# A change to a kernel

A Trainium2 kernel in raw Bass. Each change is traced through the code before it is run; then its result is given, and at the end why.

## The kernel

This version passes the check below. Parts that the changes do not touch are left out, as marked.

~~~python
import math
from contextlib import ExitStack
import concourse.bass as bass
from concourse import mybir
from concourse.alu_op_type import AluOpType as ALU
ACT = mybir.ActivationFunctionType
F32 = mybir.dt.float32
F32R = mybir.dt.float32r
F16 = mybir.dt.float16
BF16 = mybir.dt.bfloat16
AX_X = mybir.AxisListType.X
P = 128
NH = 16
HD = 32
# ... lines 15 to 30 left out
def at(x):
    if isinstance(x, Looped):
        assert x.offset >= 0
        return x.register * x.rate + x.offset
    assert x > 0 or isinstance(x, int)
    return x
def xattn_layer(nc, a, out):
    B, S, H = a["x"].shape
    KC = H // P
    F = a["w1"].shape[1]
    FC = F // P
    GB = 2
    NG = B // GB
# ... lines 44 to 47 left out
    assert S == P and NH * HD == H and KC == 4 and NG >= 4 and NM >= 2
    with ExitStack() as top:
# ... lines 50 to 65 left out
        WK, WQ, WV, WO = range(4)
# ... lines 67 to 101 left out
        slot_splits = {
            (-1, 2): pieces(SELF, WK), (-1, 3): pieces(SELF, WQ), (-1, 6): pieces(SELF, WV),
            (0, 3): pieces(SELF, WO),
            (NG - 1, 0): pieces(CROSS, WK), (NG - 1, 1): pieces(CROSS, WQ, FRONT),
            (NG - 1, 2): pieces(CROSS, WQ, BACK),
            (NG - 1, 4): pieces(CROSS, WV, FRONT), (NG - 1, 5): pieces(CROSS, WV, BACK),
            (NG, 5): pieces(CROSS, WO),
            (2 * NG - 1, 5): pieces(UP, 0, FRONT), (2 * NG - 1, 6): pieces(UP, 0, BACK),
# ... lines 110 to 146 left out
                    engine.wait_ge(w_hi_done, piece_no((st, u, c)))
                    if st in (SELF, CROSS) and u == WO:
                        engine.wait_ge(row_done, st + 1)
                    engine.tensor_tensor(wt[LOW_AT[st]][:, u, c], raw(st, u, c), hi_t[:, u, c], ALU.subtract
                                         ).then_inc(w_lo_pool if pool else w_lo_done, 1)
        x_in = [sem(f"x_in{b}") for b in range(GB)]
        enc_in = [sem(f"enc_in{b}") for b in range(GB)]
        mask_in = [sem(f"mask_in{b}") for b in range(GB)]
# ... lines 155 to 161 stand in the diff
        def attention(st):
            def buf(name, shape, dt=F32):
                return sb(f"a_{name}", shape, dt, st)
            x_t = buf("x_t", [P, GB, H])
            xn = buf("xn", [P, GB, H])
            enc_t = buf("enc_t", [P, GB, H])
            res_t = buf("res_t", [P, GB, H])
            y_t = buf("y_t", [P, GB, H])
# ... lines 170 to 187 left out
            ps_t = ps("a_ps_t", [P, HQ, P], F32, st)
            ps_c = ps("a_ps_c", [P, KC, P], F32, st)
            ps_q = ps("a_ps_q", [P, KC, P], F32, st)
            ps_v = [x[:].rearrange("p c t -> p (c t)") for x in (ps_c, ps_q)]
            ps_r = ps_v[1]
            ps_o = ps("a_ps_o", [P, KC, P], F32, st)
            gN = 2 * NG
            def crosses(g):
# ... lines 196 to 203 stand in the diff
                if leads(g):
                    k = (g - gN) * GB + b
                    return mlp_xT[:, h, :, k * P:(k + 1) * P]
                return xT[:, h, :, b * P:(b + 1) * P]
            def weights(g, h):
                return wt[0 if h == HI else LOW_AT[crosses(g)]]
            def lag(g, n, by):
                return (g, n - by) if n >= by else (g - 1, n - by + NS)
            def slot_no(g, n):
                return g * NS + n + 1
            def run(engine, slot):
# ... lines 215 to 220 left out
                with engine.Fori(0, NG - 4) as i:
# ... lines 222 to 224 left out
                for g in (NG - 2, NG - 1, NG, NG + 1):
                    for n in range(NS):
                        slot(g, n, True, True, True)
                with engine.Fori(0, NG - 4) as i:
                    g = Looped(i, 1, NG + 2)
                    for n in range(NS):
                        slot(g, n, True, True, True)
                for n in range(NS):
                    slot(gN - 2, n, True, True, True)
                for n in range(NS):
                    slot(gN - 1, n, True, True, False)
                for n in range(NS):
                    slot(gN, n, False, True, False)
            def split_here(g, n):
                return slot_splits.get((g, n), []) if isinstance(g, int) else []
            def known(g, least):
                return not isinstance(g, int) or g >= least
            with nc.Block() as block:
                @block.sync
                def _(sp):
                    def row(g, b):
                        r = (g - gN if leads(g) else g - NG if crosses(g) else g) * GB + b
                        return r if isinstance(r, int) else bass.ds(at(r), 1)
                    def load_x(g, b):
                        if known(g, 1):
                            sp.wait_ge(s["xn_done"], at(g * GB - GB + b + 1))
                        src = x2_dram if leads(g) else x1_dram if crosses(g) else a["x"]
                        sp.dma_start(x_t[:, b], src[row(g, b)]).then_inc(x_in[b], 16)
                    def load_enc(g, b):
                        if known(g, NG + 1):
                            sp.wait_ge(s["encT_done"], at((g - NG) * GB - GB + b + 1))
                        sp.dma_start(enc_t[:, b], a["ctx"][row(g, b)]).then_inc(enc_in[b], 16)
                    def load_mask(g, b):
                        if known(g, 1):
                            sp.wait_ge(s["mask_ready"], at(2 * ((g - 1) * GB + b + 1)))
                        src = a["mask_cross"][row(g, b), 0] if crosses(g) else a["mask_self"][0, 0]
                        sp.dma_start(m_raw[:, b], src).then_inc(mask_in[b], 16)
                    def load_res(g, b):
                        if known(g, 1):
                            sp.wait_ge(s["y_done"], at((g - 1) * GB + b + 1))
                        src = x1_dram if crosses(g) else a["x"]
                        sp.dma_start(res_t[:, b], src[row(g, b)]).then_inc(res_in[b], 16)
                    def store(g, b):
                        sp.wait_ge(s["y_done"], at(g * GB + b + 1))
                        dst = x2_dram if crosses(g) else x1_dram
                        sp.dma_start(dst[row(g, b)], y_t[:, b]).then_inc(stored[b], 16)
                    def weight_piece(g, n):
                        if not isinstance(g, int):
# ... lines 273 to 277 left out
                        if g in (NG + 1, gN - 1):
                            if g == NG + 1 and n == 0:
                                sp.wait_ge(s["o_done"], NG * GB)
                                load_params(sp, UP)
                            load_raw(sp, UP, *divmod((g == gN - 1) * NS + n, KC))
                        if g == gN and n < 3:
                            done, count = (("k_done", KC), ("q_done", KC), ("v_done", GB))[n]
                            sp.wait_ge(s[done], gN * count)
# ... lines 286 to 292 stand in the diff
                            load_norm(sp, CROSS if g == NG - 2 else UP)
# ... lines 294 to 300 stand in the diff
                            load_enc(g + 1, 0)
                            load_enc(g + 1, 1)
                        if n == 3 and cur and nxt:
                            load_mask(g + 1, 0)
                            load_mask(g + 1, 1)
                        if n in (2, 5) and prev:
                            store(g - 1, n // 5)
                        if n in (4, 6) and cur:
# ... lines 309 to 325 left out
                def _(pe):
                    def scores(g, b):
                        pe.wait_ge(s["k_copied"], at((g + 1) * KC))
                        pe.wait_ge(s["q_copied"], at((g + 1) * KC))
                        if b > 0 or known(g, 1):
                            pe.wait_ge(s["masked"], at((g * GB + b) * KC))
                        cols = slice(b * P, (b + 1) * P)
                        for c in range(KC):
                            for j in range(HQ):
                                r = slice(HD * j, HD * (j + 1))
                                last = nc.tensor.matmul(ps_s[:, j, c], q_t[r, c, cols], k_t[r, c, cols],
                                                        start=True, stop=True)
                        last.then_inc(s["sc_done"], 1)
                    def transpose_probs(g, n):
                        pe.wait_ge(s["normal"], at(slot_no(g, n)))
                        if n >= 1 or known(g, 1):
                            pe.wait_ge(s["pT_copied"], at(slot_no(*lag(g, n, 1))))
                        for j in range(HQ):
                            last = nc.tensor.transpose(ps_t[:, j], p_s[:, n % 2, j], ident[:])
                        last.then_inc(s["pt_done"], 1)
                    def weigh_values(g, n):
                        b, c = divmod(n, KC)
                        pe.wait_ge(s["pT_copied"], at(slot_no(g, n)))
                        if c == 0:
                            pe.wait_ge(s["v_copied"], at(g * GB + b + 1))
                            if b > 0 or known(g, 1):
                                pe.wait_ge(s["cTl_done"], at(g * GB + b))
                        for j in range(HQ):
                            h = HQ * c + j
                            last = nc.tensor.matmul(ps_o[HD * j:HD * (j + 1), c], v_t[:, b, HD * h:HD * (h + 1)],
                                                    pT[:, n % 2, j], start=True, stop=True)
                        last.then_inc(s["pv_done"], 1)
                    def columns(g, unit, xt, c, done):
                        k = 0
                        for hw, hx in PASSES:
                            for kc in range(KC):
                                last = nc.tensor.matmul((ps_c if unit == WK else ps_q)[:, 0:GB],
# ... lines 363 to 365 left out
                        last.then_inc(s[done], 1)
                    def rows(g, unit, half, bank, lhs, done):
                        steps = [(hx, hw, kc) for hx, hw in PASSES for kc in range(KC)]
                        n = len(steps) // 2
                        for k in range(half * n, half * n + n):
                            hx, hw, kc = steps[k]
                            last = nc.tensor.matmul(bank, lhs(hx, kc), weights(g, hw)[:, unit, kc],
                                                    start=(k == 0), stop=(k == 2 * n - 1))
                        if half == 1:
                            last.then_inc(s[done], 1)
                    def keys(g, c):
                        if c == 0:
                            pe.wait_ge(s["xTl_done"], at((g + 1) * GB))
                            if crosses(g):
                                pe.wait_ge(s["encTl_done"], at((g - NG + 1) * GB))
                            if opens(g):
                                wait_split(pe, crosses(g), WK)
                        if c > 0:
                            pe.wait_ge(s["k_copied"], at(g * KC + c))
                        columns(g, WK, encT if crosses(g) else xT, c, "k_done")
                    def queries(g, c):
                        if c == 0 and opens(g):
                            wait_split(pe, crosses(g), WQ)
                        if c > 0:
                            pe.wait_ge(s["q_copied"], at(g * KC + c))
                        elif known(g, 2):
                            pe.wait_ge(s["y_copied"], at((g - 1) * GB))
                        elif known(g, 1):
                            pe.wait_ge(s["v_copied"], at(g * GB))
                        columns(g, WQ, xT, c, "q_done")
                    def values(g, b, half):
# ... lines 397 to 402 stand in the diff
                                pe.wait_ge(s["q_copied"], at((g + 1) * KC))
                            if b == 0 and opens(g):
                                pe.wait_ge(row_ready, 1 + crosses(g))
                                wait_split(pe, crosses(g), WV)
                        kv_t = encT if crosses(g) else xT
                        rows(g, WV, half, ps_v[b], lambda h, kc: kv_t[:, h, kc, b * P:(b + 1) * P], "v_done")
                    def outputs(g, b, half, cur):
                        if half == 0:
                            pe.wait_ge(s["cTl_done"], at(g * GB + b + 1))
                            if b == 0:
                                if cur:
                                    pe.wait_ge(s["q_copied"], at((g + 2) * KC))
                                else:
                                    pe.wait_ge(s["y_copied"], at(g * GB))
                            elif cur:
                                pe.wait_ge(s["v_copied"], at((g + 2) * GB))
                            else:
                                pe.wait_ge(s["y_copied"], at(g * GB + 1))
                            if b == 0 and opens(g):
                                wait_split(pe, crosses(g), WO)
                        rows(g, WO, half, ps_r, lambda h, kc: cT[:, b, h, kc], "o_done")
                    def flip(src, b, done):
                        for kc in range(KC):
                            last = nc.tensor.transpose(ps_c[:, kc], src[:, b, kc * P:(kc + 1) * P], ident[:])
# ... lines 427 to 442 stand in the diff
                            outputs(g - 1, n // 3, 0, cur)
                        if n in (1, 2) and cur:
                            values(g, n - 1, 0)
                        if n >= 4 and nxt:
# ... lines 447 to 452 stand in the diff
                            values(g, n - 1, 1)
                        if n == 3 and prev:
                            outputs(g - 1, 1, 1, cur)
                        if n >= 4 and nxt:
                            queries(g + 1, n - 4)
                        if cur if n >= 2 else prev:
# ... lines 459 to 474 stand in the diff
                        pe.wait_ge(raw_in[st % 2][WO], arrived(st))
                        pe.wait_ge(cv_ready, st + 1)
                        for c in range(KC):
                            last = nc.tensor.matmul(ps_c[:].rearrange("p c t -> p (c t)"), cv[:, c],
                                                    raw(st, WO, c), start=(c == 0), stop=(c == KC - 1))
                        last.then_inc(row_done, 1)
                    pe.wait_ge(s_const, CONSTANTS)
                    run(pe, slot)
                @block.scalar
                def _(act):
                    def copy_probs(g, n):
                        act.wait_ge(s["pt_done"], at(slot_no(g, n)))
                        if n >= 2 or known(g, 1):
                            act.wait_ge(s["pv_done"], at(slot_no(*lag(g, n, 2))))
                        nc.scalar.copy(pT[:, n % 2], ps_t[:]).then_inc(s["pT_copied"], 1)
                    def exponent(g, n):
                        act.wait_ge(s["masked"], at(slot_no(g, n)))
                        if n >= 2 or known(g, 1):
                            act.wait_ge(s["pt_done"], at(slot_no(*lag(g, n, 2))))
                            act.wait_ge(s["inverted"], at(slot_no(*lag(g, n, 2))))
                        for j in range(HQ):
                            last = nc.scalar.activation(p_s[:, n % 2, j], t_s[:, n % 2, j], ACT.Exp, scale=-1.0,
                                                        bias=mx[:, n % 2, j:j + 1],
                                                        accum_out=sums[:, n % 2, j:j + 1])
                        last.then_inc(s["exp_done"], 1)
                    def copy_cols(g, c, unit, dst_t, done, copied):
                        act.wait_ge(s[done], at(g * KC + c + 1))
                        if known(g, 1):
                            act.wait_ge(s["sc_done"], at(g * GB))
                        if c == 0 and opens(g):
                            act.wait_ge(par_in[crosses(g)], par_loads(crosses(g)))
                        nc.scalar.activation(dst_t[:, c], (ps_c if unit == WK else ps_q)[:, 0:GB].rearrange("p b t -> p (b t)"), ACT.Identity,
                                             bias=bias_cols[:, crosses(g), KC * unit + c:KC * unit + c + 1]
                                             ).then_inc(s[copied], 1)
                    def copy_values(g, b):
                        act.wait_ge(s["v_done"], at(g * GB + b + 1))
                        if known(g, 1):
                            act.wait_ge(s["pv_done"], at(slot_no(g - 1, KC * b + KC - 1)))
                        nc.scalar.copy(v_t[:, b], ps_v[b]).then_inc(s["v_copied"], 1)
                    def output_row(g, b):
                        act.wait_ge(s["o_done"], at(g * GB + b + 1))
                        if known(g, 1):
# ... lines 517 to 523 left out
                    def flip_x(g, b):
                        free = [("q_done", g * KC)] if known(g, 1) else []
                        if leads(g):
                            free = [("sc_done", gN * GB)]
                        elif known(g, 1) and not crosses(g - 1):
                            free.append(("v_done", (g - 1) * GB + b + 1))
                        high_flip(x_cols(g, HI, b), "xT_done", g * GB + b + 1, free, "xTh_done")
                    def flip_enc(g, b):
                        free = [("k_done", g * KC), ("v_done", (g - 1) * GB + b + 1)] if known(g, NG + 1) else []
                        high_flip(encT[:, HI, :, b * P:(b + 1) * P], "encT_done", (g - NG) * GB + b + 1, free,
                                  "encTh_done")
                    def high_context(g, b):
                        act.wait_ge(s["pv_done"], at(slot_no(g, KC * b + KC - 1)))
                        if known(g, 1):
                            act.wait_ge(s["o_done"], at((g - 1) * GB + b + 1))
                        nc.scalar.copy(cT[:, b, HI], ps_o[:]).then_inc(s["cTh_done"], 1)
                    def slot(g, n, cur, prev, nxt):
                        if cur if n >= 3 else prev:
                            copy_probs(*lag(g, n, 3))
                        if cur if n >= 1 else prev:
                            exponent(*lag(g, n, 1))
                        if n >= 4 and nxt:
                            copy_cols(g + 1, n - 4, WK, k_t, "k_done", "k_copied")
                        if n == 2 and prev:
                            high_context(g - 1, 1)
                        if n == 6 and cur:
# ... lines 550 to 555 stand in the diff
                            copy_values(g, n - 1)
                        if n >= 4 and nxt:
# ... lines 558 to 571 stand in the diff
                                done, count = (("k_done", KC), ("q_done", KC), ("v_done", GB), ("o_done", GB))[u]
                                act.wait_ge(s[done], st * NG * count)
                            high_weights(act, [(st, u, c)], wt[0])
                    act.wait_ge(s_const, CONSTANTS)
                    run(act, slot)
                @block.vector
                def _(dve):
                    def scale_scores(g, n):
                        b, c = divmod(n, KC)
                        dve.wait_ge(s["sc_done"], at(g * GB + b + 1))
                        if c == 0:
                            dve.wait_ge(s["mask_ready"], at(2 * (g * GB + b + 1)))
                        nc.vector.tensor_tensor(ps_s[:, :, c], ps_s[:, :, c],
                                                m_mul[:, b].unsqueeze(1).to_broadcast([P, HQ, P]),
# ... lines 586 to 592 stand in the diff
                                out=t_s[:, n % 2, j], in0=ps_s[:, j, c], in1=m_add[:, b], scale=-1.0,
                                scalar=LEAST, op0=ALU.add, op1=ALU.min, accum_out=mx[:, n % 2, j:j + 1])
                        last.then_inc(s["masked"], 1)
                    def invert_sums(g, n):
                        dve.wait_ge(s["exp_done"], at(slot_no(g, n)))
                        if n >= 2 or known(g, 1):
                            dve.wait_ge(s["normal"], at(slot_no(*lag(g, n, 2))))
                        nc.vector.reciprocal(rcp[:, n % 2], sums[:, n % 2]).then_inc(s["inverted"], 1)
# ... lines 601 to 603 left out
                    def flip_x(g, b):
                        low_flip(x_cols(g, HI, b), x_cols(g, LO, b), "xTh_done", g * GB + b + 1, "xTl_done", ps_c)
                    def flip_enc(g, b):
                        cols = slice(b * P, (b + 1) * P)
                        low_flip(encT[:, HI, :, cols], encT[:, LO, :, cols], "encTh_done", (g - NG) * GB + b + 1,
                                 "encTl_done", ps_c)
                    def low_context(g, b):
                        low_flip(cT[:, b, HI], cT[:, b, LO], "cTh_done", g * GB + b + 1, "cTl_done", ps_o)
                    def statistics(g, b):
                        dve.wait_ge(x_in[b], at(16 * (g + 1)))
                        nc.vector.bn_stats(stat[:, b], x_t[:, b]).then_inc(s["stats_done"], 1)
                    def moments(g, b):
                        nc.vector.bn_aggr(mv[:, b], stat[:, b]).then_inc(s["aggr_done"], 1)
                    def centre(g, b):
                        k = g * GB + b + 1
                        dve.wait_ge(s["aggr_done"], at(k))
                        if known(g, 1):
                            dve.wait_ge(s["xT_done"], at(k - GB))
                        if isinstance(g, int) and g in (0, NG, gN) and b == 0:
                            dve.wait_ge(norm_in, 32 * (1 + g // NG))
                        nc.vector.scalar_tensor_tensor(
                            out=xn[:, b], in0=x_t[:, b], scalar=mv[:, b, 0:1], in1=norm_row[:, 0],
                            op0=ALU.subtract, op1=ALU.mult).then_inc(s["centred"], 1)
                    def norm(g, b):
                        k = g * GB + b + 1
                        dve.wait_ge(s["centred"], at(k))
                        dve.wait_ge(s["rstd_done"], at(k))
                        nc.vector.scalar_tensor_tensor(
# ... lines 632 to 680 stand in the diff
                            dve.wait_ge(row_done, 1)
                        for c in range(KC):
                            k = KC * WV + c
                            last = nc.vector.tensor_scalar(cv[:, c], ones[:].to_broadcast([P, P]),
                                                           bias_cols[:, st, k:k + 1], None, ALU.mult)
                        last.then_inc(cv_ready, 1)
                    def add_row(st):
                        dve.wait_ge(row_done, st + 1)
                        nc.vector.tensor_tensor(bias_row[:, st], ps_v[0],
                                                bias_row[:, st], ALU.add).then_inc(row_ready, 1)
                    def split_weights(g, n):
                        if not isinstance(g, int):
                            return
                        if opens(g) and n == 0:
                            spread_value_bias(int(crosses(g)))
                        low_weights(nc.vector, split_here(g, n), wt[0], False)
                    for b in range(GB):
                        statistics(0, b)
                    for b in range(GB):
                        dve.wait_ge(s["stats_done"], b + 1)
                        moments(0, b)
                    for b in range(GB):
                        centre(0, b)
                    for b in range(GB):
                        norm(0, b)
# ... lines 706 to 708 left out
                def _(pool):
                    def root(g, b):
                        pool.wait_ge(s["aggr_done"], at(g * GB + b + 1))
                        nc.gpsimd.tensor_tensor(rstd[:, b], mv[:, b, 1:2], eps_t[:], ALU.add
                                                ).then_inc(s["eps_added"], 1)
                        pool.wait_ge(s["eps_added"], at(g * GB + b + 1))
                        nc.gpsimd.tensor_tensor(rstd[:, b], rstd[:, b], neg_half[:], ALU.pow
                                                ).then_inc(s["rstd_done"], 1)
                    def prepare_mask(g, b):
                        k = 2 * (g * GB + b)
                        pool.wait_ge(mask_in[b], at(16 * (g + 1)))
                        if known(g, 1):
                            pool.wait_ge(s["masked"], at(slot_no(g - 1, KC * b + KC - 1)))
# ... lines 722 to 725 left out
                    def normalise(g, n):
                        pool.wait_ge(s["inverted"], at(slot_no(g, n)))
                        nc.gpsimd.tensor_tensor(p_s[:, n % 2], p_s[:, n % 2],
                                                rcp[:, n % 2].unsqueeze(2).to_broadcast([P, HQ, P]),
                                                ALU.mult).then_inc(s["normal"], 1)
                    def output_row(g, b):
                        k = g * GB + b + 1
                        pool.wait_ge(s["y_copied"], at(k))
                        pool.wait_ge(s["res_ready"], at(k))
                        nc.gpsimd.tensor_tensor(y_t[:, b], y_t[:, b], res_t[:, b],
                                                ALU.add).then_inc(s["y_done"], 1)
                    def residual(g, b):
                        pool.wait_ge(res_in[b], at(16 * (g + 1)))
                        if b == 0 and opens(g):
                            pool.wait_ge(row_ready, 1 + crosses(g))
# ... lines 741 to 755 stand in the diff
                        if n == 6 and cur:
                            residual(g, 0)
                        if n == 0 and prev:
                            residual(g - 1, 1)
                    nc.gpsimd.memset(eps_t[:], EPS).then_inc(s_const, 1)
                    nc.gpsimd.memset(neg_half[:], -0.5).then_inc(s_const, 1)
                    nc.gpsimd.memset(ident[:], 0.0).then_inc(s_const, 1)
                    nc.gpsimd.memset(ones[:], 1.0).then_inc(s_const, 1)
# ... lines 764 to 767 left out
                    root(0, 0)
                    root(0, 1)
# ... lines 770 to 776 left out
        def mlp(st, x_src, dst):
# ... lines 778 to 794 left out
            def known(g, least):
                return not isinstance(g, int) or g >= least
# ... lines 797 to 802 left out
            def split_here(j):
                part = step_splits.get(j, [])
                return part, (down_hi if part and part[0][0] == DOWN else wt[0])
            def row(g, b):
                r = g * MB + b
                return r if isinstance(r, int) else bass.ds(at(r), 1)
            with nc.Block() as block:
                @block.sync
                def _(sp):
                    def load_x(g, b):
                        if b >= 2 or known(g, 2):
                            sp.wait_ge(m["m_xn_done"], at((g - 1) * MB + b - 1))
                        sp.dma_start(x_t[:, b % 2], x_src[row(g, b)]).then_inc(m_x_in[b], 16)
                    def load_res(g, b):
                        if known(g, 1):
# ... lines 818 to 822 left out
                    def steps(g, prev, nxt):
                        if prev:
# ... lines 825 to 831 left out
                        if nxt:
                            for b in range(MB):
                                load_x(g + 1, b)
                        if not prev:
                            for b in range(GB):
                                sp.wait_ge(stored[b], 16 * 2 * NG)
                    for b in range(GB):
                        sp.wait_ge(stored[b], 16 * (NG + 2 * MB // GB))
# ... lines 840 to 845 left out
                def _(pe):
                    def up(g, j):
                        if j == 0 and known(g, 1):
                            pe.wait_ge(m["m_xTl_done"], at(g * MB))
                        if j % KC == 0 and not known(g, 1):
                            wait_split(pe, UP, j // KC)
                        if j >= 2 or known(g, 1):
                            pe.wait_ge(m["gelu_done"], at(g * FC + j - 1))
                        k = 0
                        for hw, hx in PASSES:
                            for kc in range(KC):
                                last = nc.tensor.matmul(
# ... lines 858 to 860 left out
                        last.then_inc(m["h_done"], 1)
                    def down(g, j, b):
                        if b == 0:
                            pe.wait_ge(m["gl_done"], at(g * FC + j + 1))
                            if j % KC == 0 and not known(g, 1):
                                wait_split(pe, DOWN, j // KC)
                        if j == 0 and known(g, 1):
                            pe.wait_ge(m["m_y_done"], at((g - 1) * MB + b + 1))
                        for x, (hg, hw) in enumerate(PASSES):
                            last = nc.tensor.matmul(ps_y[b][:], g_r[:, j % 2, hg, b * P:(b + 1) * P],
                                                    w2[hw][:, j // KC, j % KC],
                                                    start=(j == 0 and x == 0), stop=(j == FC - 1 and x == 2))
                        if b == MB - 1 or j == FC - 1:
                            last.then_inc(m["down_done"], 1)
                    def flip(g, b):
                        pe.wait_ge(m["m_xn_done"], at((g - 1) * MB + b + 1))
                        if b >= 2 or known(g, 2):
                            pe.wait_ge(m["m_xTl_done"], at((g - 1) * MB + b - 1))
                        for kc in range(KC):
                            last = nc.tensor.transpose(ps_x[b % 2][:, kc], xn[:, b, kc * P:(kc + 1) * P], ident[:])
                        last.then_inc(m["m_xT_done"], 1)
                    def steps(g, prev, nxt):
                        for j in range(FC):
# ... lines 884 to 887 left out
                            if j >= FC - 2 and nxt:
                                flip(g + 1, j - FC + 2)
                        for b in range(MB):
                            down(g, FC - 2, b)
                            if b == 1 and nxt:
                                flip(g + 1, 2)
                        for b in range(MB):
                            if b == 1 and nxt:
# ... lines 896 to 899 left out
                def _(act):
                    def gelu(g, j):
                        act.wait_ge(m["h_done"], at(g * FC + j + 1))
                        if j >= 2 or known(g, 1):
# ... lines 904 to 910 left out
                    def high(g, j):
# ... lines 912 to 914 left out
                        elif known(g, 1):
                            act.wait_ge(m["down_done"], at(g * (FC + MB - 1) - (MB if j == 0 else 0)))
                        nc.scalar.copy(g_r[:, j % 2, HI], g_t[:, j % 2]).then_inc(m["gh_done"], 1)
                    def steps(g, prev, nxt):
                        for j in range(FC):
                            gelu(g, j)
                            high(g, j)
                            if not prev:
                                high_weights(act, *split_here(j))
                        if nxt:
# ... lines 925 to 928 left out
                def _(dve):
# ... lines 930 to 940 left out
                    def statistics(g, b):
                        dve.wait_ge(m_x_in[b], at(16 * g))
                        nc.vector.bn_stats(stat[:, b], x_t[:, b % 2]).then_inc(m["m_stats_done"], 1)
                    def norm(g, b):
                        k = (g - 1) * MB + b + 1
                        nc.vector.bn_aggr(mv[:, b], stat[:, b]).then_inc(m["m_aggr_done"], 1)
                        dve.wait_ge(m["m_aggr_done"], at(k))
                        if known(g, 2):
                            dve.wait_ge(m["m_xT_done"], at(k - MB))
                        nc.vector.scalar_tensor_tensor(
                            out=xn[:, b], in0=x_t[:, b % 2], scalar=mv[:, b, 0:1], in1=norm_row[:, 0],
                            op0=ALU.subtract, op1=ALU.mult).then_inc(m["m_centred"], 1)
                        dve.wait_ge(m["m_centred"], at(k))
                        dve.wait_ge(m["m_rstd_done"], at(k))
                        nc.vector.scalar_tensor_tensor(
                            out=xn[:, b], in0=xn[:, b], scalar=rstd[:, b], in1=norm_row[:, 1],
                            op0=ALU.mult, op1=ALU.add).then_inc(m["m_xn_done"], 1)
# ... lines 958 to 962 left out
                    def steps(g, prev, nxt):
                        for j in range(FC):
                            b = j - 4
                            norms = nxt and 0 <= b < MB
                            if norms:
                                statistics(g + 1, b)
                            low(g, j, g * MB + b + 1 if norms else None)
                            if norms:
                                norm(g + 1, b)
                            if not prev:
                                low_weights(nc.vector, *split_here(j), False)
                        if nxt:
# ... lines 975 to 980 left out
                def _(pool):
                    def root(g, b):
                        pool.wait_ge(m["m_aggr_done"], at((g - 1) * MB + b + 1))
                        nc.gpsimd.tensor_tensor(rstd[:, b], mv[:, b, 1:2], eps_t[:], ALU.add
                                                ).then_inc(m["m_eps_added"], 1)
                        pool.wait_ge(m["m_eps_added"], at((g - 1) * MB + b + 1))
                        nc.gpsimd.tensor_tensor(rstd[:, b], rstd[:, b], neg_half[:], ALU.pow
                                                ).then_inc(m["m_rstd_done"], 1)
# ... lines 989 to 992 left out
                    def steps(g, prev, nxt):
                        for j in range(FC):
                            if 8 <= j < 8 + MB:
                                residual(g, j - 8)
                            if nxt and 0 <= j - 4 < MB:
                                root(g + 1, j - 4)
                            if not prev:
# ... lines 1000 to 1026 left out
~~~

## The check

Each version is built for the chip and then run in the instruction-level simulator with its race detector on. The run must end, and the outputs must be finite and agree with the reference within bounds. A version can fail by a data race, a semaphore race, a deadlock, NaN or inf, wrong values, a read of memory that it has not written, or a refusal by the build. The simulator fills memory that was never written with NaN and refuses most reads of bytes that still belong to an earlier tile. The race detector takes semaphore waits and drains, with what follows from them, as order. Queue order serves between TensorE's matmuls and transposes, except in the row-tile case below; on another engine it does not order a compute instruction's write after an earlier compute instruction's read, whatever the distance. It also counts as data races, when nothing orders them, two engines on one PSUM bank and 32-partition quadrant, reads included; two matmuls from different row tiles of one tiling mode into one bank and quadrant; and two Pool instructions in which different Q7 cores both read or both write the same 16 partitions, the cores being counted from each operand's start partition. A wait on an engine's compute instruction covers its earlier compute instructions. Most reads of SBUF or PSUM bytes last written under another tensor's name are refused, padding included.

## Change 1, to the kernel above

~~~diff
--- before.py
+++ after.py
@@ -155,7 +155,7 @@
         res_in = [sem(f"res_in{b}") for b in range(GB)]
         stored = [sem(f"stored{b}") for b in range(GB)]
         names = ("sc_done pt_done pv_done k_done q_done v_done o_done xT_done encT_done cT_done exp_done pT_copied "
-                 "k_copied q_copied v_copied xTh_done encTh_done cTh_done scaled masked  inverted normal "
+                 "k_copied q_copied v_copied xTh_done encTh_done cTh_done scaled mask_begun masked  inverted normal "
                  "y_copied xTl_done encTl_done cTl_done stats_done aggr_done "
                  "rstd_done xn_done centred eps_added y_done mask_ready res_ready")
         s = {name: sem(name) for name in names.split()}
@@ -196,8 +196,19 @@
                 return (g.offset if isinstance(g, Looped) else g) >= NG
             def leads(g):
                 return isinstance(g, int) and g >= gN
-            def norms_next(g, cur, nxt):
-                return (cur and nxt) or leads(g + 1 if isinstance(g, int) else 0)
+            def norms_ahead(g):
+                return not isinstance(g, int) or g + 2 <= gN + 1
+            def flips(g, n, nxt, last):
+                if not nxt:
+                    at_end = {(gN - 1, 4): (gN, 0), (gN - 1, 5): (gN, 1), (gN, 0): (gN + 1, 0), (gN, 1): (gN + 1, 1)}
+                    return [("x", *at_end[g, n])] if last and (g, n) in at_end else []
+                if not crosses(g + 1):
+                    return [("x", g + 1, n - 2)] if last and n in (2, 3) else []
+                if opens(g + 1):
+                    return [("x", g + 1, n - 2), ("enc", g + 1, n - 2)] if last and n in (2, 3) else []
+                if last:
+                    return [("enc", g + 1, 0)] if n == 2 else []
+                return {0: [("x", g + 1, 0)], 2: [("x", g + 1, 1)], 3: [("enc", g + 1, 1)]}.get(n, [])
             def opens(g):
                 return isinstance(g, int) and g in (0, NG)
             def x_cols(g, h, b):
@@ -286,7 +297,7 @@
                             for c in range(KC):
                                 load_raw(sp, DOWN, n, c)
                     def slot(g, n, cur, prev, nxt):
-                        if n == 3 and isinstance(g, int) and g in (NG - 2, gN - 2):
+                        if n == 0 and isinstance(g, int) and g in (NG - 2, gN - 2):
                             for b in range(GB):
                                 sp.wait_ge(stored[b], 16 * (NG - 4 if g == NG - 2 else NG + 3))
                             sp.wait_ge(s["xn_done"], (g + 2) * GB)
@@ -294,7 +305,7 @@
                         if n == 0 and isinstance(g, int) and g == NG + 1:
                             for b in range(GB):
                                 sp.wait_ge(stored[b], 16 * NG)
-                        if n == 3 and (nxt or leads(g + 2 if isinstance(g, int) else 0) and g < gN):
+                        if n == (0 if g != -1 else 2) and norms_ahead(g):
                             load_x(g + 2, 0)
                             load_x(g + 2, 1)
                         if n == 0 and cur and nxt and crosses(g + 1):
@@ -397,6 +408,8 @@
                         if half == 0:
                             if b == 0:
                                 pe.wait_ge(s["k_copied"], at((g + 1) * KC))
+                                if crosses(g) and not (isinstance(g, int) and g == gN - 1):
+                                    pe.wait_ge(s["xTl_done"], at((g + 1) * GB + 1))
                             elif known(g, 1):
                                 pe.wait_ge(s["y_copied"], at((g - 1) * GB + 1))
                             else:
@@ -427,16 +440,27 @@
                         last.then_inc(s[done], 1)
                     def flip_x(g, b):
                         pe.wait_ge(s["xn_done"], at(g * GB + b + 1))
-                        if b == 1 and crosses(g) and not leads(g):
-                            pe.wait_ge(s["encTl_done"], at((g - NG) * GB + b))
-                        elif b == 1 or leads(g) and g > gN:
+                        if b == 1 and opens(g) and crosses(g):
+                            pe.wait_ge(s["encTl_done"], 1)
+                        elif b == 1:
                             pe.wait_ge(s["xTl_done"], at(g * GB + b))
+                        elif leads(g) and g > gN:
+                            pe.wait_ge(s["xTl_done"], g * GB)
+                        elif leads(g) or known(g, 1) and not crosses(g - 1):
+                            pe.wait_ge(s["v_copied"], at((g - 1) * GB + 1))
                         elif known(g, 1):
+                            pe.wait_ge(s["k_copied"], at(g * KC))
+                        if b == 1 and known(g, 1) and crosses(g - 1) and not leads(g):
                             pe.wait_ge(s["v_copied"], at((g - 1) * GB + 1))
                         flip(xn, b, "xT_done")
                     def flip_enc(g, b):
                         pe.wait_ge(enc_in[b], at(16 * (g - NG + 1)))
-                        pe.wait_ge(s["xTl_done"], at(g * GB + b + 1))
+                        if opens(g):
+                            pe.wait_ge(s["xTl_done"], g * GB + b + 1)
+                        elif b == 0:
+                            pe.wait_ge(s["xTl_done"], at(g * GB + GB))
+                        else:
+                            pe.wait_ge(s["encTl_done"], at((g - NG) * GB + b))
                         flip(enc_t, b, "encT_done")
                     def slot(g, n, cur, prev, nxt):
                         if n in (0, 3) and prev:
@@ -447,6 +471,8 @@
                             keys(g + 1, n - 4)
                         if cur if n >= 3 else prev:
                             weigh_values(*lag(g, n, 3))
+                        for what, k, b in flips(g, n, nxt, False):
+                            (flip_x if what == "x" else flip_enc)(k, b)
                         if n == 0 and prev:
                             outputs(g - 1, 0, 1, cur)
                         if n in (1, 2) and cur:
@@ -459,16 +485,12 @@
                             transpose_probs(*lag(g, n, 2))
                         if n == 0 and opens(g):
                             bias_products(g)
-                        if n in (2, 3) and nxt:
-                            flip_x(g + 1, n - 2)
-                            if crosses(g + 1):
-                                flip_enc(g + 1, n - 2)
+                        for what, k, b in flips(g, n, nxt, True):
+                            (flip_x if what == "x" else flip_enc)(k, b)
                         if n == 3 and cur:
                             scores(g, 1)
                         if n == 7 and nxt:
                             scores(g + 1, 0)
-                        if n in (0, 1, 4, 5) and leads(g):
-                            flip_x(g + n // 4, n % 4)
                     def bias_products(g):
                         st = int(crosses(g))
                         pe.wait_ge(s["k_copied"], (g + 1) * KC)
@@ -550,6 +572,8 @@
                             high_context(g, 0)
                         if cur or prev:
                             split_weights(g, n)
+                        for what, k, b in flips(g, n, nxt, False):
+                            (flip_x if what == "x" else flip_enc)(k, b)
                         if n in (0, 3) and prev:
                             output_row(g - 1, n // 3)
                         if n in (1, 2) and cur:
@@ -558,14 +582,10 @@
                             copy_cols(g + 1, n - 4, WQ, q_t, "q_done", "q_copied")
                         if not (cur or prev) and n < 4:
                             split_weights(g, n)
-                        if n in (2, 3) and nxt:
-                            flip_x(g + 1, n - 2)
-                            if crosses(g + 1):
-                                flip_enc(g + 1, n - 2)
+                        for what, k, b in flips(g, n, nxt, True):
+                            (flip_x if what == "x" else flip_enc)(k, b)
                         if not (cur or prev) and n >= 4:
                             split_weights(g, n)
-                        if n in (0, 1, 4, 5) and leads(g):
-                            flip_x(g + n // 4, n % 4)
                     def split_weights(g, n):
                         for st, u, c in split_here(g, n):
                             if st > SELF:
@@ -586,7 +606,7 @@
                                                 ALU.mult).then_inc(s["scaled"], 1)
                     def mask_scores(g, n):
                         b, c = divmod(n, KC)
-                        if not known(g, 1) and n < 2:
+                        if not known(g, 1) and (n < 2 or c == 0):
                             dve.wait_ge(s["scaled"], at(slot_no(g, n)))
                         for j in range(HQ):
                             last = nc.vector.tensor_tensor_reduce(
@@ -632,49 +652,52 @@
                             out=xn[:, b], in0=xn[:, b], scalar=rstd[:, b], in1=norm_row[:, 1],
                             op0=ALU.mult, op1=ALU.add).then_inc(s["xn_done"], 1)
                     def slot(g, n, cur, prev, nxt):
-                        ahead = norms_next(g, cur, nxt)
+                        ahead = norms_ahead(g)
                         if n == 1 and opens(g):
                             add_row(int(crosses(g)))
+                        if n % KC == 0 and (cur if n >= 2 else prev):
+                            invert_sums(*lag(g, n, 2))
                         if cur:
                             scale_scores(g, n)
-                        if n == 2 and ahead:
-                            norm(g + 1, 1)
-                        if n == 0 and ahead:
-                            statistics(g + 1, 0)
-                            statistics(g + 1, 1)
-                        if n == 0 and ahead and cur:
-                            dve.wait_ge(s["stats_done"], at((g + 1) * GB + 2))
-                        if cur if n >= 2 else prev:
+                        if n == 7 and ahead:
+                            norm(g + 2, 1)
+                        if n == 5 and ahead:
+                            statistics(g + 2, 0)
+                            statistics(g + 2, 1)
+                        if n == 5 and ahead and cur:
+                            dve.wait_ge(s["stats_done"], at((g + 2) * GB + 2))
+                        if n % KC == 0 and cur and known(g, 1):
+                            dve.wait_ge(s["scaled"], at(slot_no(g, n)))
+                            dve.sem_inc(s["mask_begun"], 1)
+                        if n % KC and (cur if n >= 2 else prev):
                             if cur:
                                 dve.wait_ge(s["scaled"], at(slot_no(g, n)))
                             invert_sums(*lag(g, n, 2))
                         if cur:
                             mask_scores(g, n)
-                        if n == 0 and ahead:
+                        if n == 5 and ahead:
                             if not cur:
-                                dve.wait_ge(s["stats_done"], (g + 1) * GB + 2)
-                            moments(g + 1, 0)
-                            moments(g + 1, 1)
-                        if n == 1 and ahead:
-                            centre(g + 1, 0)
-                            norm(g + 1, 0)
-                            centre(g + 1, 1)
+                                dve.wait_ge(s["stats_done"], (g + 2) * GB + 2)
+                            moments(g + 2, 0)
+                            moments(g + 2, 1)
+                        if n == 6 and ahead:
+                            centre(g + 2, 0)
+                            norm(g + 2, 0)
+                            centre(g + 2, 1)
                         if n == 2 and prev:
                             low_context(g - 1, 1)
                         if n == 6 and cur:
                             low_context(g, 0)
+                        for what, k, b in flips(g, n, nxt, False):
+                            (flip_x if what == "x" else flip_enc)(k, b)
                         if cur or prev:
                             split_weights(g, n)
                         elif n < 4:
                             split_weights(g, n)
-                        if n in (2, 3) and nxt:
-                            flip_x(g + 1, n - 2)
-                            if crosses(g + 1):
-                                flip_enc(g + 1, n - 2)
+                        for what, k, b in flips(g, n, nxt, True):
+                            (flip_x if what == "x" else flip_enc)(k, b)
                         if not (cur or prev) and n >= 4:
                             split_weights(g, n)
-                        if n in (0, 1, 4, 5) and leads(g):
-                            flip_x(g + n // 4, n % 4)
                     def spread_value_bias(st):
                         dve.wait_ge(par_in[st], par_loads(st))
                         if st == CROSS:
@@ -741,15 +764,15 @@
                         nc.gpsimd.tensor_tensor(res_t[:, b], res_t[:, b], bias_row[:, crosses(g)],
                                                 ALU.add).then_inc(s["res_ready"], 1)
                     def slot(g, n, cur, prev, nxt):
+                        if cur if n >= 2 else prev:
+                            normalise(*lag(g, n, 2))
                         if n == 0 and cur:
                             prepare_mask(g, 1)
                         if n == 7 and nxt:
                             prepare_mask(g + 1, 0)
-                        if cur if n >= 2 else prev:
-                            normalise(*lag(g, n, 2))
-                        if n == 0 and norms_next(g, cur, nxt):
-                            root(g + 1, 0)
-                            root(g + 1, 1)
+                        if n == 5 and norms_ahead(g):
+                            root(g + 2, 0)
+                            root(g + 2, 1)
                         low_weights(nc.gpsimd, split_here(g, n), wt[0], True)
                         if n in (1, 4) and prev:
                             output_row(g - 1, n // 4)
~~~

### Trace

1. Hunks in order.
 - names: new semaphore `mask_begun`.
 - helpers: `norms_ahead`, and `flips` (which x/enc transposes run in which slot).
 - SP: `load_norm` and its waits move from n=3 to n=0; `load_x(g+2)` moves to n=0 (n=2 in slot -1).
 - PE `values`: extra `xTl_done` wait, bank `ps_c`. PE `flip_x`/`flip_enc`: new waits on `ps_c`. PE slot: flips in two positions.
 - ACT slot: the same two positions.
 - DVE: `mask_scores` wait; `invert_sums` first at n=0,4; `mask_begun` increment; norms for g+2 at n=5,6,7; flips.
 - Pool: `normalise` before `prepare_mask`; `root(g+2)` at n=5.

2. `mask_begun`: the only new use is `dve.sem_inc(s["mask_begun"], 1)`. Nobody waits on it, so no wait can be met wrongly. The spelling of the call cannot be checked from the printed lines.

3. Is every norm produced exactly once? The prologue does group 0. Slot -1 does 1, slot g does g+2, and slot gN-1 does gN+1; `g + 2 <= gN + 1` stops at gN. The second loop has g=NG+2..2NG-3, so g+2 ends at 2NG-1, and `leads` being false for a Looped value is right. CROSS and UP norm rows are needed at groups NG and gN, reached from integer slots NG-2 and gN-2, so the `norm_in` waits of 64 and 96 are emitted.

4. `norm_row` overwrite: SP at (NG-2, 0) waits `xn_done` >= NG*GB, which group NG-1's norm reaches at DVE (NG-3, 7). Its `load_x(NG-1)` was issued at (NG-3, 0). No cycle, and the old row has been read.

5. DRAM reads of `x1_dram`: load_x(NG) at slot NG-2 follows `stored` >= 16*(NG-4). Slots NG-2..NG read x1 groups 0..2, which needs NG-4 >= 3. The size is not printed, but slots and wait values are the old ones; only n moved. Group 3 is read at (NG+1, 0), behind `16 * NG` in code order. For x2, NG+3 covers groups 0 and 1. The counts are reachable: by (NG-2, 0) NG-3 stores per b have been issued.

6. `x_t`, `stat`, `mv`, `rstd`, `xn` are single per b. `load_x(g+2)` waits group g+1's `xn_done`. `statistics(g+2)` overwrites `stat` after `centre(g+1)` waited `aggr_done`. `moments(g+2)` overwrites `mv` after `norm(g+1)` waited `centred` and `rstd_done`, covering DVE's and Pool's reads. `root(g+2)` waits `aggr_done`, covering the earlier DVE norm. `centre(g+2)` waits `xT_done` for group g+1, whose flips stand at n=0..3 (n=4,5 in slot gN-1), before n=6. Slot -1: not cur, so the wait `stats_done` >= 4 comes before moments(1).

7. `ps_c`, steady cross slot G, N=G+1. PE at n=0 runs flip_x(N,0), waiting `k_copied` N*KC: keys(G,3) evacuated. n=1: values(G,0) waits `xTl_done` N*GB+1, so both flip readers are finished (DVE waits ACT's `xTh_done`). n=2: flip_x(N,1) waits `xTl_done` N*GB+1 and `v_copied` G*GB+1. Then flip_enc(N,0) waits `xTl_done` N*GB+2. n=3: flip_enc(N,1) waits `encTl_done`. n=4: keys wait both low counts. Each handover has a wait.

8. Slot NG, n=0 is special: after flip_x(NG+1,0), `bias_products` writes `ps_c` with only `k_copied`, `raw_in` and `cv_ready`. Can it overwrite the flip while ACT or DVE reads it? DVE runs the early flip before `split_weights`, whose `spread_value_bias` increments `cv_ready`. A wait on that increment covers the earlier low flip, itself behind `xTh_done`. Closed by `pe.wait_ge(cv_ready, st + 1)`. values(NG,0) then waits `row_ready` 2.

9. Opening group NG: order x0, enc0, x1, enc1 with waits `v_copied`, `xTl_done` NG*GB+1, `encTl_done` 1, `xTl_done` NG*GB+2. Self groups keep n=2,3 and `v_copied`, then `xTl_done`.

10. Tail: flip_x(gN,0) at (gN-1, 4) waits `v_copied` (gN-1)*GB+1, the last `ps_c` user; values(gN-1,0) rightly omits the xTl wait. b=1 waits xTl gN*GB+1. At (gN, 0) the wait is (gN+1)*GB. `mlp_xT` is now written earlier; what it shares is left out, while the guard `sc_done` gN*GB remains and is met by scores at (gN-1, 3). ACT's later `copy_cols` do not exist, since nxt is false.

11. SBUF targets. xT for N cross: free is `q_done` N*KC; values read encT when g-1 crosses, so no further reader. encT b=0 is refilled at n=2 after `v_done` G*GB+1 (PE n=1), b=1 at n=3 after `v_done` G*GB+2 (PE n=2).

12. Deadlock by the early flips? ACT n=2 waits for flip_x(N,1) before copy_values(G,1); that flip's own waits need only ACT n=1 and DVE slot 0. PE flip_enc(N,0) needs DVE n=2's early flip, behind low_context(G-1,1), which needs weigh_values(G-1,7), earlier in PE n=2. PE n=1 needs DVE slot 0: `invert_sums(G-1,6)` waits the exponent of ACT slot (G-1, 7). All point backwards.

13. DVE at n=0,4: `invert_sums` first still waits `exp_done` of n-2, protecting `t_s` and `mx`. The `scaled` wait before masking stands explicitly for known g; for g=0, n=4 the new `c == 0` clause supplies it. n=1,2,3 and 5,6,7 keep the old wait. In slot gN, n=0 and n=1 still invert the last two.

14. Pool: normalise(G-1,6) at n=0 waits the inversion that DVE now does first; DVE needs `prepare_mask(G,1)` only at n=4. `root` at n=5 serves DVE's n=6, with aggr done at DVE n=5 before it.

15. SP slot 0, n=0 now waits norm(1) of DVE (-1, 7), behind the WV split at (-1, 6). Its raw loads are left out; they precede slot 0 as far as the schedule suggests.

16. No fault follows from the printed lines. The riskiest access is `bias_products` into `ps_c` behind the new flip in slot NG, closed by `cv_ready`. Residual risk lies in the memory shared by `mlp_xT` and the hidden SP lines. A pass is to be expected.

Verdict before the run: it passes the check (chance of passing: 80 in 100).

### Result

The version passed the check. It also gave the right result on a Trainium2 chip.

## Why change 1 passed

A near version failed with a data race:

~~~text
PsumBankConflict: PSUM bank conflict (core 0): Activation READ(a_ps_c) and the earlier PE WRITE(a_ps_c) both use PSUM bank 5, partitions 0-31, and nothing orders them: the earlier instruction is PE instruction #4343 and engine Activation is only synchronized with PE instructions through #4340.
Prior Instruction I-2478 :  PE Matmult out=[dt.float32@a_ps_c_set:[[512, 128], [1, 512]]] in=[dt.float32r@wt0_set+5120:[[8192, 128], [1, 512]], dt.float32r@a_encT_set+1536:[[2048, 128], [1, 128]]] start_tensor_calc=False stop_tensor_calc=False tile_size=(128, 128) tile_position=(0, 0) 
[cut]
~~~

From that version to this one (the hunks that bear on the fault; 5 others are left out):

~~~diff
--- before.py
+++ after.py
@@ -199,13 +199,15 @@
             def norms_ahead(g):
                 return not isinstance(g, int) or g + 2 <= gN + 1
-            def flips(g, n, nxt):
+            def flips(g, n, nxt, last):
                 if not nxt:
                     at_end = {(gN - 1, 4): (gN, 0), (gN - 1, 5): (gN, 1), (gN, 0): (gN + 1, 0), (gN, 1): (gN + 1, 1)}
-                    return [("x", *at_end[g, n])] if (g, n) in at_end else []
+                    return [("x", *at_end[g, n])] if last and (g, n) in at_end else []
                 if not crosses(g + 1):
-                    return [("x", g + 1, n - 2)] if n in (2, 3) else []
+                    return [("x", g + 1, n - 2)] if last and n in (2, 3) else []
                 if opens(g + 1):
-                    return [("x", g + 1, n - 2), ("enc", g + 1, n - 2)] if n in (2, 3) else []
-                return [("x", g + 1, n)] if n < 2 else [("enc", g + 1, n - 2)] if n < 4 else []
+                    return [("x", g + 1, n - 2), ("enc", g + 1, n - 2)] if last and n in (2, 3) else []
+                if last:
+                    return [("enc", g + 1, 0)] if n == 2 else []
+                return {0: [("x", g + 1, 0)], 2: [("x", g + 1, 1)], 3: [("enc", g + 1, 1)]}.get(n, [])
             def opens(g):
                 return isinstance(g, int) and g in (0, NG)
@@ -407,4 +409,6 @@
                             if b == 0:
                                 pe.wait_ge(s["k_copied"], at((g + 1) * KC))
+                                if crosses(g) and not (isinstance(g, int) and g == gN - 1):
+                                    pe.wait_ge(s["xTl_done"], at((g + 1) * GB + 1))
                             elif known(g, 1):
                                 pe.wait_ge(s["y_copied"], at((g - 1) * GB + 1))
~~~

In steady cross slots the transpose of x for the next group goes into `ps_c` at n=0, ahead of `values(g, 0)`, which writes `ps_v[0]`, the same bank. `k_copied` only shows that the keys left it. The added `pe.wait_ge(s["xTl_done"], at((g + 1) * GB + 1))` holds the values back until DVE's low flip is done, and that flip waits on ACT's `xTh_done`.

The near version also transposed x at n=0 (`[("x", g + 1, n)] if n < 2`) but lacked that wait. Its message names a PE matmul into `a_ps_c` from `wt0` and `a_encT`. Offset 5120 is unit 2 (`WV`), chunk 2. Offset 1536 is half 1, chunk 2, b=0, so this is `values(g, 0)`. The ACT read is likely the high flip of x, b=0, since ACT's value copy waits on `v_done`. ACT was synchronized only through #4340, the write was #4343.

The exemption `g == gN - 1` is needed: group gN's x is flipped only at n=4, so a wait at n=1 would never end.

Rule, from the message and the Trainium skill's page on PSUM: two engines on one bank and quadrant must be ordered.

The trace in hindsight. The forecast was right. Step 7 decided it: it names the `xTl_done` N*GB+1 wait before `values(G,0)` and why both flip readers are then finished. Step 10 rightly keeps the gN-1 exemption. Step 16 ranks `bias_products` as riskiest, while the near version broke at the values write that step 7 closes. Steps 2, 5, 10 and 15 left doubts on unseen matter: the `sem_inc` call, the size of NG, the memory beside `mlp_xT`, and SP's raw loads. The pass settles these for the shapes tested; the chip result agrees for the run made.

To carry over. When a transpose is moved ahead of another writer of the same PSUM bank, check that the later writer waits on the last reader of the transpose, and that the wait is left out where that transpose comes later in program order.
